# Loading the key and value weights from the Activation queue in state_space, and a new order for the end of each attention batch on TensorE and VectorE

A Trainium2 kernel in raw Bass, reviewed for correctness before it was run.

## The reference

~~~python
import numpy as np
import jax
import jax.numpy as jnp
def _softmax(x, axis=-1):
    return jax.nn.softmax(x, axis=axis)
def _gelu(x):
    return jax.nn.gelu(x, approximate=True)
def _silu(x):
    return jax.nn.silu(x)
def _sigmoid(x):
    return jax.nn.sigmoid(x)
def _layernorm(x, axis=-1, eps=1e-05):
    m = jnp.mean(x, axis=axis, keepdims=True)
    v = jnp.var(x, axis=axis, keepdims=True)
    return (x - m) / jnp.sqrt(v + eps)
def _scatter_add(tgt, idx, src, axis=0):
    return tgt.at[idx].add(src)
def _segment_sum(src, seg, n):
    return jax.ops.segment_sum(src, seg, n)
kernel_name = 'mk_decoder_preln_d1_seqx_r2_47a5e5'
def setup_inputs(seed: int=0):
    np.random.seed(seed)
    _w = jnp.asarray
    def _rec_inputs():
        import jax
        import jax.numpy as jnp
        _rk = jax.random.key(seed)
        x = -0.0003929 + 0.9999 * jax.random.normal(jax.random.fold_in(_rk, 1), (8, 224, 512), jnp.float32)
        _lenS = 224 - jax.random.randint(jax.random.fold_in(_rk, 7), (8,), 0, max(1, 224 // 4) + 1, jnp.int32)
        _lenS2 = 750 - jax.random.randint(jax.random.fold_in(_rk, 8), (8,), 0, max(1, 750 // 4) + 1, jnp.int32)
        _ctx_512P = jax.random.normal(jax.random.fold_in(_rk, 11), (8, 16, 256), jnp.float32)
        _ctx_512c = jax.random.dirichlet(jax.random.fold_in(_rk, 511), 0.3 * jnp.ones((16,), jnp.float32), (8, 750))
        _ctx_512t = jnp.einsum('bsk,bkd->bsd', _ctx_512c, _ctx_512P)
        _ctx_512t = _ctx_512t * jax.lax.rsqrt(jnp.mean(jnp.square(_ctx_512t)) + 1e-12) * 0.953939
        ctx_512 = -1.39393e-06 + 0.999914 * (_ctx_512t + 0.3 * jax.random.normal(jax.random.fold_in(_rk, 611), (8, 750, 256), jnp.float32))
        return (x, ctx_512)
    x, ctx_512 = _rec_inputs()
    def _L0_attn_setup():
        import jax, jax.numpy as jnp
        import numpy as np
        D_CONV = 4
        DT_RANK = 64
        D_STATE = 16
        def silu(v):
            return v * jax.nn.sigmoid(v)
        key = jax.random.key(seed)
        ks = jax.random.split(key, 10)
        B, L, d_model, d_inner = (2, 1024, 512, 1024)
        def nrm(k, shape, scale):
            return jax.random.normal(k, shape, dtype=jnp.float32) * scale
        A = jnp.tile(jnp.arange(1, D_STATE + 1, dtype=jnp.float32), (d_inner, 1))
        return {'x': nrm(ks[0], (B, L, d_model), 1.0), 'W_in': nrm(ks[1], (d_model, 2 * d_inner), d_model ** (-0.5)), 'conv_w': nrm(ks[2], (d_inner, D_CONV), D_CONV ** (-0.5)), 'conv_b': nrm(ks[3], (d_inner,), 0.02), 'W_x': nrm(ks[4], (d_inner, DT_RANK + 2 * D_STATE), d_inner ** (-0.5)), 'W_dt': nrm(ks[5], (DT_RANK, d_inner), DT_RANK ** (-0.5)), 'b_dt': nrm(ks[6], (d_inner,), 0.02), 'A_log': jnp.log(A), 'D': jnp.ones((d_inner,), dtype=jnp.float32), 'W_out': nrm(ks[7], (d_inner, d_model), d_inner ** (-0.5))}
    _L0_attn_all = _L0_attn_setup()
    _L0_attn_in = {k: v for k, v in _L0_attn_all.items() if k in ('W_in', 'conv_w', 'conv_b', 'W_x', 'W_dt', 'b_dt', 'A_log', 'D', 'W_out')}
    del _L0_attn_all
    def _L0_xattn_setup():
        import jax, jax.numpy as jnp
        import numpy as np
        HEADS = 16
        D_MODEL = 512
        IMG_MODEL = 256
        D_K = D_MODEL // HEADS
        key = jax.random.key(seed)
        ks = jax.random.split(key, 12)
        B, LQ, LKV = (8, 1024, 512)
        s_dm = 1.0 / np.sqrt(D_MODEL)
        s_im = 1.0 / np.sqrt(IMG_MODEL)
        return {'q': jax.random.normal(ks[0], (B, LQ, D_MODEL), jnp.float32), 'k': jax.random.normal(ks[1], (B, LKV, IMG_MODEL), jnp.float32), 'v': jax.random.normal(ks[2], (B, LKV, IMG_MODEL), jnp.float32), 'Wq': jax.random.normal(ks[3], (D_MODEL, D_MODEL), jnp.float32) * s_dm, 'bq': jnp.zeros((D_MODEL,), jnp.float32), 'Wk': jax.random.normal(ks[4], (IMG_MODEL, D_MODEL), jnp.float32) * s_im, 'bk': jnp.zeros((D_MODEL,), jnp.float32), 'Wv': jax.random.normal(ks[5], (IMG_MODEL, D_MODEL), jnp.float32) * s_im, 'bv': jnp.zeros((D_MODEL,), jnp.float32), 'Wo': jax.random.normal(ks[6], (D_MODEL, D_MODEL), jnp.float32) * s_dm, 'bo': jnp.zeros((D_MODEL,), jnp.float32)}
    _L0_xattn_all = _L0_xattn_setup()
    _L0_xattn_in = {k: v for k, v in _L0_xattn_all.items() if k in ('Wq', 'bq', 'Wk', 'bk', 'Wv', 'bv', 'Wo', 'bo')}
    del _L0_xattn_all
    def _L0_ffn_setup():
        import jax, jax.numpy as jnp
        import numpy as np
        key = jax.random.key(seed)
        ks = jax.random.split(key, 6)
        B, L, D, E = (4, 1024, 512, 4)
        H = 4 * D
        x = jax.random.normal(ks[0], (B, L, D), dtype=jnp.float32)
        rW1 = jax.random.normal(ks[1], (D, 2 * D), dtype=jnp.float32) * (2.0 / D) ** 0.5
        rb1 = jnp.zeros((2 * D,), dtype=jnp.float32)
        rW2 = jax.random.normal(ks[2], (2 * D, E), dtype=jnp.float32) * (2.0 / (2 * D)) ** 0.5
        rb2 = jnp.zeros((E,), dtype=jnp.float32)
        We1 = jax.random.normal(ks[3], (E, D, H), dtype=jnp.float32) * (2.0 / D) ** 0.5
        be1 = jnp.zeros((E, H), dtype=jnp.float32)
        We2 = jax.random.normal(ks[4], (E, H, D), dtype=jnp.float32) * (2.0 / H) ** 0.5
        be2 = jnp.zeros((E, D), dtype=jnp.float32)
        return {'x': x, 'rW1': rW1, 'rb1': rb1, 'rW2': rW2, 'rb2': rb2, 'We1': We1, 'be1': be1, 'We2': We2, 'be2': be2}
    _L0_ffn_all = _L0_ffn_setup()
    _L0_ffn_in = {k: v for k, v in _L0_ffn_all.items() if k in ('rW1', 'rb1', 'rW2', 'rb2', 'We1', 'be1', 'We2', 'be2')}
    del _L0_ffn_all
    return {'x': x, 'ctx_512': ctx_512, 'L0_attn_W_in': _L0_attn_in['W_in'], 'L0_attn_conv_w': _L0_attn_in['conv_w'], 'L0_attn_conv_b': _L0_attn_in['conv_b'], 'L0_attn_W_x': _L0_attn_in['W_x'], 'L0_attn_W_dt': _L0_attn_in['W_dt'], 'L0_attn_b_dt': _L0_attn_in['b_dt'], 'L0_attn_A_log': _L0_attn_in['A_log'], 'L0_attn_D': _L0_attn_in['D'], 'L0_attn_W_out': _L0_attn_in['W_out'], 'L0_xattn_Wq': _L0_xattn_in['Wq'], 'L0_xattn_bq': _L0_xattn_in['bq'], 'L0_xattn_Wk': _L0_xattn_in['Wk'], 'L0_xattn_bk': _L0_xattn_in['bk'], 'L0_xattn_Wv': _L0_xattn_in['Wv'], 'L0_xattn_bv': _L0_xattn_in['bv'], 'L0_xattn_Wo': _L0_xattn_in['Wo'], 'L0_xattn_bo': _L0_xattn_in['bo'], 'L0_ffn_rW1': _L0_ffn_in['rW1'], 'L0_ffn_rb1': _L0_ffn_in['rb1'], 'L0_ffn_rW2': _L0_ffn_in['rW2'], 'L0_ffn_rb2': _L0_ffn_in['rb2'], 'L0_ffn_We1': _L0_ffn_in['We1'], 'L0_ffn_be1': _L0_ffn_in['be1'], 'L0_ffn_We2': _L0_ffn_in['We2'], 'L0_ffn_be2': _L0_ffn_in['be2']}
def reference(x, ctx_512, L0_attn_W_in, L0_attn_conv_w, L0_attn_conv_b, L0_attn_W_x, L0_attn_W_dt, L0_attn_b_dt, L0_attn_A_log, L0_attn_D, L0_attn_W_out, L0_xattn_Wq, L0_xattn_bq, L0_xattn_Wk, L0_xattn_bk, L0_xattn_Wv, L0_xattn_bv, L0_xattn_Wo, L0_xattn_bo, L0_ffn_rW1, L0_ffn_rb1, L0_ffn_rW2, L0_ffn_rb2, L0_ffn_We1, L0_ffn_be1, L0_ffn_We2, L0_ffn_be2):
    import jax
    import jax.numpy as jnp
    def _L0_attn_ref(x, W_in, conv_w, conv_b, W_x, W_dt, b_dt, A_log, D, W_out):
        import jax, jax.numpy as jnp
        import numpy as np
        D_CONV = 4
        DT_RANK = 64
        D_STATE = 16
        def silu(v):
            return v * jax.nn.sigmoid(v)
        B, L, _ = x.shape
        d_inner = W_dt.shape[1]
        xz = x @ W_in
        xb, z = jnp.split(xz, 2, axis=-1)
        xp = jnp.pad(xb, ((0, 0), (D_CONV - 1, 0), (0, 0)))
        xc = sum((xp[:, k:k + L, :] * conv_w[:, k] for k in range(D_CONV))) + conv_b
        xb = silu(xc)
        x_dbl = xb @ W_x
        dt_low, Bm, Cm = jnp.split(x_dbl, [DT_RANK, DT_RANK + D_STATE], axis=-1)
        dt = jax.nn.softplus(dt_low @ W_dt + b_dt)
        A = -jnp.exp(A_log)
        def step(h, inp):
            dt_t, B_t, C_t, x_t = inp
            dA = jnp.exp(A * dt_t[..., None])
            h = h * dA + (x_t * dt_t)[..., None] * B_t[:, None, :]
            y = jnp.einsum('bdn,bn->bd', h, C_t)
            return (h, y)
        xs = (dt.swapaxes(0, 1), Bm.swapaxes(0, 1), Cm.swapaxes(0, 1), xb.swapaxes(0, 1))
        h0 = jnp.zeros((B, d_inner, D_STATE), dtype=x.dtype)
        _, ys = jax.lax.scan(step, h0, xs)
        y = ys.swapaxes(0, 1) + xb * D
        out = y * silu(z)
        return out @ W_out
    def _L0_xattn_ref(q, k, v, Wq, bq, Wk, bk, Wv, bv, Wo, bo):
        import jax, jax.numpy as jnp
        import numpy as np
        HEADS = 16
        D_MODEL = 512
        IMG_MODEL = 256
        D_K = D_MODEL // HEADS
        B, LQ, _ = q.shape
        LKV = k.shape[1]
        qh = (q @ Wq + bq).reshape(B, LQ, HEADS, D_K).transpose(0, 2, 1, 3)
        kh = (k @ Wk + bk).reshape(B, LKV, HEADS, D_K).transpose(0, 2, 1, 3)
        vh = (v @ Wv + bv).reshape(B, LKV, HEADS, D_K).transpose(0, 2, 1, 3)
        scale = 1.0 / np.sqrt(D_K)
        scores = jnp.einsum('bhqd,bhkd->bhqk', qh, kh) * scale
        attn = jax.nn.softmax(scores, axis=-1)
        out = jnp.einsum('bhqk,bhkd->bhqd', attn, vh)
        concat = out.transpose(0, 2, 1, 3).reshape(B, LQ, D_MODEL)
        return concat @ Wo + bo
    def _L0_ffn_ref(x, rW1, rb1, rW2, rb2, We1, be1, We2, be2):
        import jax, jax.numpy as jnp
        import numpy as np
        E = We1.shape[0]
        top_k = min(2, E)
        rh = jax.nn.gelu(x @ rW1 + rb1, approximate=False)
        router_logits = rh @ rW2 + rb2
        router_probs = jax.nn.softmax(router_logits, axis=-1)
        expert_weights, expert_indices = jax.lax.top_k(router_probs, top_k)
        one_hot = jax.nn.one_hot(expert_indices, E, dtype=x.dtype)
        token_mask = one_hot.sum(axis=2)
        combine_w = (one_hot * expert_weights[..., None]).sum(axis=2)
        out = jnp.zeros_like(x)
        for e in range(E):
            xi = x * token_mask[..., e:e + 1]
            h = jax.nn.gelu(xi @ We1[e] + be1[e], approximate=False)
            yo = h @ We2[e] + be2[e]
            out = out + yo * combine_w[..., e:e + 1]
        return out
    x = x + _L0_attn_ref(_layernorm(x, axis=-1), L0_attn_W_in, L0_attn_conv_w, L0_attn_conv_b, L0_attn_W_x, L0_attn_W_dt, L0_attn_b_dt, L0_attn_A_log, L0_attn_D, L0_attn_W_out)
    x = x + _L0_xattn_ref(_layernorm(x, axis=-1), ctx_512, ctx_512, L0_xattn_Wq, L0_xattn_bq, L0_xattn_Wk, L0_xattn_bk, L0_xattn_Wv, L0_xattn_bv, L0_xattn_Wo, L0_xattn_bo)
    x = x + _L0_ffn_ref(_layernorm(x, axis=-1), L0_ffn_rW1, L0_ffn_rb1, L0_ffn_rW2, L0_ffn_rb2, L0_ffn_We1, L0_ffn_be1, L0_ffn_We2, L0_ffn_be2)
    return x
_drawn_inputs = setup_inputs
def setup_inputs(seed=0):
    import zlib
    import numpy as np
    out = dict(_drawn_inputs(seed))
    spreads = {'L0_attn_D': (1.0, 0.2),
     'L0_xattn_bq': (0.0, 0.286),
     'L0_xattn_bk': (0.0, 2.0),
     'L0_xattn_bv': (0.0, 0.1),
     'L0_xattn_bo': (0.0, 0.1),
     'L0_ffn_rb1': (0.0, 0.1),
     'L0_ffn_rb2': (0.0, 0.1),
     'L0_ffn_be1': (0.0, 0.1),
     'L0_ffn_be2': (0.0, 0.1)}
    factors = {'L0_attn_b_dt': 5.519, 'L0_attn_conv_b': 2.842}
    for name, (base, spread) in spreads.items():
        noise = np.random.default_rng([zlib.crc32(name.encode()), seed]).standard_normal(out[name].shape)
        drawn = base * np.exp(spread * noise) if base else spread * noise
        out[name] = jnp.asarray(drawn.astype(out[name].dtype))
    for name, factor in factors.items():
        out[name] = (out[name] * factor).astype(out[name].dtype)
    return out
~~~

## The kernel before

This version passed the check below.

Parts that the change does not touch are left out, as marked.

~~~python
from contextlib import ExitStack
import concourse.bass as bass
from concourse import mybir
F32 = mybir.dt.float32
F32R = mybir.dt.float32r
I32 = mybir.dt.int32
U32 = mybir.dt.uint32
ALU = mybir.AluOpType
ACT = mybir.ActivationFunctionType
AX = mybir.AxisListType
P = 128
EPS = 1e-5
B, L, DM = 8, 224, 512
T = B * L
TT = 112
NT = T // TT
KC = DM // P
DI = 1024
CC = DI // P
TAPS = 4
R, NS = 64, 16
XR = R + 2 * NS
GB = 2
G = B // GB
GL = GB * L
HS = NS // 2
HBUF, DBUF = 4, 2
UB_FREE = 3
CTX, CD = 750, 256
CT = 125
NC = CTX // CT
CK = CD // P
HEADS, DK = 16, 32
HALF = CTX // 2
RH = 1024
RC = RH // P
E, H = 4, 2048
HC = H // P
SLOTS = T
GT = 2 * P
EG = SLOTS // GT
XS = (E * SLOTS // 512 + 1) * 512
def mamba_in(nc, x, W_in, conv_w, conv_b, W_x, W_dt, b_dt, ident_in, xb_d, z_d, dt_d, u_d, bc_d, xs_d):
    ctx = ExitStack()
    sems = []
    with ctx:
        def sb(name, shape, dt=F32):
            return ctx.enter_context(nc.sbuf_tensor("a_" + name, shape, dt))
        def sem(name):
            sems.append(nc.alloc_semaphore(name="a_" + name))
# ... lines 51 to 72 left out
        ps = ctx.enter_context(nc.psum_tensor("a_ps", [P, 8, 512], F32))
        loaded = sem("loaded")
        x_loaded = [sem(f"x_loaded{g}") for g in range(G)]
        w_in_loaded = [sem("xb_w_loaded"), sem("z_w_loaded")]
        stats_done, mv_done, var_done, std_done, rstd_done = (sem(n) for n in ("stats", "mv", "var", "std", "rstd"))
# ... lines 78 to 87 left out
        N_LOADS = 7
# ... lines 89 to 91 left out
        def _(sp):
            sp.sem_inc(z_stored, 1)
            x_v = x.rearrange("b (u p) d -> p (b u) d", p=TT)
            for g in range(G):
                sp.dma_start(x_sb[:, 4 * g:4 * g + 4], x_v[:, 4 * g:4 * g + 4]).then_inc(x_loaded[g], 16)
            sp.dma_start(ident[:], ident_in).then_inc(loaded, 16)
            sp.dma_start(cw[:], conv_w.rearrange("(c p) k -> p c k", p=P)).then_inc(loaded, 16)
# ... lines 99 to 129 left out
        def _(pool):
# ... lines 131 to 140 left out
            for g in range(G):
                pool.wait_ge(x_loaded[g], 16)
            for half in range(2):
                split(0, half)
# ... lines 145 to 157 left out
        def _(dve):
            nc.vector.memset(xpad[:, :, 0:TAPS - 1], 0.0).then_inc(pad_zeroed, 1)
            for i in range(NT):
                if i % 4 == 0:
                    dve.wait_ge(x_loaded[i // 4], 16)
                nc.vector.bn_stats(st[:, i], x_sb[:, i]).then_inc(stats_done, 1)
            for i in range(NT):
# ... lines 165 to 297 left out
def state_space(nc, A_log, D, ident_in, xb_d, z_d, dt_d, u_d, bc_d, y_d, ctxT_in, Wk, bk, Wv, kh_d, kl_d, v_d):
    ctx = ExitStack()
    with ctx:
        def sb(name, shape, dt=F32):
            return ctx.enter_context(nc.sbuf_tensor("s_" + name, shape, dt))
        def sem(name):
            return ctx.enter_context(nc.semaphore("s_" + name))
        ident = sb("ident", [P, P])
        A = sb("A", [P, CC, NS])
        Dv = sb("D", [P, CC])
        Bc = sb("Bc", [P, NS, GL])
        Cc = sb("Cc", [P, 2, NS, GL])
        decay = sb("decay", [P, DBUF, HS, GL])
        h = sb("h", [P, HBUF, HS, GL])
        early = sb("early", [P, 2, 2, GL])
        late = sb("late", [P, 2, 2, GL])
        wk, wv, bkc = sb("wk", [P, CK, DM]), sb("wv", [P, CK, DM]), sb("bkc", [P, KC])
        cxT = sb("cxT", [P, CK, CTX])
        kh, kl = sb("kh", [P, CTX], F32R), sb("kl", [P, CTX], F32R)
        v = sb("v", [CT, 2, DM])
        ps = ctx.enter_context(nc.psum_tensor("s_ps", [P, 2, 512], F32))
        kps = ctx.enter_context(nc.psum_tensor("s_kps", [P, 2, 2, 512], F32))
        vps = ctx.enter_context(nc.psum_tensor("s_vps", [P, 2, 512], F32))
        consts = sem("consts")
        a_step, a_done = sem("a_step"), sem("a_done")
        b_loaded = [sem("b_loaded0"), sem("b_loaded1")]
        c_loaded = [sem("c_loaded0"), sem("c_loaded1")]
        early_loaded = [sem("early_loaded0"), sem("early_loaded1")]
        late_loaded = [sem("late_loaded0"), sem("late_loaded1")]
        y_stored = [sem("y_stored0"), sem("y_stored1")]
        edge_done = sem("edge_done")
        decay_done, ub_done, scan_done, hc_done, sum_done, y1_done, y_done = (
            sem(n) for n in ("decay_done", "ub_done", "scan_done", "hc_done", "sum_done", "y1_done", "y_done"))
        ctx_loaded, kv_free, k_mm, v_mm, k_done, k_split, v_done, kh_stored, kl_stored = (
            sem(n) for n in ("ctx_loaded", "kv_free", "k_mm", "v_mm", "k_done", "k_split", "v_done", "kh_stored", "kl_stored"))
        v_stored = [sem("v_stored0"), sem("v_stored1")]
        V_TILES = [(0, 1), (2, 3), (4,), (5,)]
        block = ctx.enter_context(nc.Block())
        def batch(gg, pair, c):
            return gg * (2 * GB) + (GB * pair + c // 4)
        UNITS = 2 * CC
# ... lines 339 to 344 left out
                pair = pair - 1
            return t[:, bass.ds(gg * (2 * GL) + pair * GL, GL)]
        def behind(eng, gg, pair, c, body):
            if c >= 0 or pair > 0 or gg is LAST:
                body(gg, pair, c)
            else:
                with eng.If(gg > 0):
                    body(nc.s_assert_within(gg, 1, LAST - 1, skip_runtime_bounds_check_because="the branch is for gg > 0"),
                         pair, c)
        LAST = G // 2
        def wait_slot(eng, loaded, gg, pair, c, dmas):
            eng.wait_ge(loaded[c % 2], gg * (16 * dmas * CC) + 16 * dmas * ((pair * CC + c) // 2 + 1))
        @block.sync
        def _(sp):
            sp.dma_start(ident[:], ident_in).then_inc(consts, 16)
            sp.dma_start(A[:], A_log.rearrange("(c p) n -> p c n", p=P)).then_inc(consts, 16)
            sp.dma_start(Dv[:], D).then_inc(consts, 16)
            sp.dma_start(wk[:], Wk.rearrange("(k p) n -> p k n", p=P)).then_inc(consts, 16)
            sp.dma_start(wv[:], Wv.rearrange("(k p) n -> p k n", p=P)).then_inc(consts, 16)
            sp.dma_start(bkc[:], bk).then_inc(consts, 16)
            with sp.Fori(0, G // 2) as gg:
                for pair in range(2):
                    for c in range(CC):
                        sp.wait_ge(decay_done, unit(gg, pair, 2 * c + 1))
                        sp.wait_ge(ub_done, unit(gg, pair, 2 * c + 1))
                        for j, src in enumerate((dt_d, u_d)):
                            sp.dma_start(early[:, c % 2, j], cols(src[c], gg, pair)).then_inc(early_loaded[c % 2], 16)
                        if c == 0:
                            for s in range(2):
                                sp.wait_ge(ub_done, unit(gg, pair, UB_FREE - 1 + s))
                                sp.dma_start(Bc[:, s * HS:(s + 1) * HS], cols(bc_d[s * HS:(s + 1) * HS], gg, pair).partition_broadcast(P)
                                             ).then_inc(b_loaded[s], 16)
                        if c % 4 == 0:
                            b = batch(gg, pair, c)
                            sp.wait_ge(kv_free, b + 1)
                            sp.dma_start(cxT[:], ctxT_in[bass.ds(b, 1)].rearrange("a (k p) t -> p (a k) t", p=P)).then_inc(ctx_loaded, 16)
        @block.gpsimd
        def _(pool):
            nc.gpsimd.sem_inc(ub_done, UB_FREE)
            with pool.Fori(0, G // 2) as gg:
                for pair in range(2):
                    for c in range(CC):
                        wait_slot(pool, early_loaded, gg, pair, c, 2)
                        for s in range(2):
                            if c == 0:
                                pool.wait_ge(b_loaded[s], gg * 32 + pair * 16 + 16)
                            pool.wait_ge(sum_done, unit(gg, pair, 2 * c + s + 1))
                            u = early[:, c % 2, 1].unsqueeze(1).to_broadcast([P, HS, GL])
                            nc.gpsimd.tensor_tensor(h[:, (2 * c + s) % HBUF], Bc[:, s * HS:(s + 1) * HS], u,
                                                    ALU.mult).then_inc(ub_done, 1)
        @block.scalar
        def _(act):
            act.sem_inc(decay_done, UB_FREE)
            for s in (kh_stored, kl_stored, *v_stored, *y_stored, k_done, v_done):
                act.sem_inc(s, 1)
            act.wait_ge(consts, 96)
            nc.scalar.activation(A[:], A[:], ACT.Exp).then_inc(a_step, 1)
            act.wait_ge(a_step, 1)
            nc.scalar.activation(A[:], A[:], ACT.Copy, scale=-1.0).then_inc(a_done, 1)
            act.wait_ge(a_done, 1)
            def store(gg, pair, c):
                act.wait_ge(y_done, chunk(gg, pair, c + 3))
                act.dma_start(cols(y_d[c % CC], gg, pair, c), late[:, c % 2, 0]).then_inc(y_stored[c % 2], 16)
            def keys_values(gg, pair, c):
                b, q = batch(gg, pair, c), c % 4
                act.wait_ge(k_mm, b * KC + (q + 1))
                act.wait_ge(kh_stored, b * (16 * KC) + (16 * q + 1))
                act.wait_ge(k_split, b * KC + (q + 2))
                nc.scalar.activation(kh[:].rearrange("p (a c) -> p a c", a=2), kps[:, c % 2, :, 0:HALF], ACT.Identity,
                                     bias=bkc[:, q:q + 1]).then_inc(k_done, 1)
                for i in V_TILES[q]:
                    act.wait_ge(v_mm, b * NC + (i + 1))
                    act.wait_ge(v_stored[i % 2], b * (16 * NC // 2) + (16 * (i // 2) + 1))
                    nc.scalar.activation(v[:, i % 2], vps[0:CT, i % 2], ACT.Copy).then_inc(v_done, 1)
                act.wait_ge(k_done, b * KC + (q + 2))
                act.dma_start(kh_d[bass.ds(b, 1), q].rearrange("a p t -> (a p) t"), kh[:].bitcast(F32)).then_inc(kh_stored, 16)
                for i in V_TILES[q]:
                    act.wait_ge(v_done, b * NC + (i + 2))
# ... lines 423 to 457 left out
        def _(dve):
# ... lines 459 to 461 left out
                xb = late[:, c % 2, 0]
                nc.vector.scalar_tensor_tensor(out=xb, in0=xb, scalar=Dv[:, c % CC:c % CC + 1],
                                               in1=ps[:, c % 2, 0:GL], op0=ALU.mult, op1=ALU.add).then_inc(y1_done, 1)
                dve.wait_ge(y1_done, chunk(gg, pair, c + 3))
                nc.vector.tensor_tensor(xb, xb, late[:, c % 2, 1], ALU.mult).then_inc(y_done, 1)
            def low_keys(gg, pair, c):
                b, q = batch(gg, pair, c), c % 4
                dve.wait_ge(k_done, b * KC + (q + 2))
                dve.wait_ge(kl_stored, b * (16 * KC) + (16 * q + 1))
                nc.vector.scalar_tensor_tensor(out=kl[:].rearrange("p (a c) -> p a c", a=2), in0=kps[:, c % 2, :, 0:HALF],
                                               scalar=bkc[:, q:q + 1], in1=kh[:].bitcast(F32).rearrange("p (a c) -> p a c", a=2),
                                               op0=ALU.add, op1=ALU.subtract).then_inc(k_split, 1)
            dve.sem_inc(scan_done, DBUF)
            dve.sem_inc(hc_done, UNITS + 1)
            dve.sem_inc(y1_done, 2)
            dve.sem_inc(y_done, 2)
            dve.sem_inc(k_split, 2)
            dve.wait_ge(consts, 96)
            with dve.Fori(0, G // 2) as gg:
                for pair in range(2):
                    for n in range(UNITS):
                        c, s, buf = n // 2, n % 2, n % HBUF
                        dve.wait_ge(decay_done, unit(gg, pair, n + 1 + UB_FREE))
                        nc.vector.memset(decay[:, s].rearrange("p n (b t) -> p (n b) t", b=GB)[:, :, 0:1],
                                         0.0).then_inc(edge_done, 1)
                        dve.wait_ge(edge_done, unit(gg, pair, n + 1))
                        dve.wait_ge(ub_done, unit(gg, pair, n + 1 + UB_FREE))
                        hv = h[:, buf].rearrange("p n t -> p (n t)")
                        nc.vector.tensor_tensor_scan(hv, decay[:, s].rearrange("p n t -> p (n t)"), hv, 0.0,
                                                     ALU.mult, ALU.add).then_inc(scan_done, 1)
                        dve.wait_ge(scan_done, unit(gg, pair, n + 1 + DBUF))
                        if n == 0:
                            dve.wait_ge(c_loaded[pair], gg * 16 + 16)
                        nc.vector.tensor_tensor(h[:, buf], h[:, buf], Cc[:, pair, s * HS:(s + 1) * HS],
                                                ALU.mult).then_inc(hc_done, 1)
                        if s == 0:
                            behind(dve, gg, pair, c - 1, outputs)
                        if s == 1:
                            low_keys(gg, pair, c)
            outputs(LAST, 0, -1)
        @block.tensor
        def _(pe):
            pe.sem_inc(sum_done, HBUF)
            pe.sem_inc(kv_free, 1)
            pe.wait_ge(consts, 96)
            with pe.Fori(0, G // 2) as gg:
                for pair in range(2):
                    for c in range(CC):
                        b, q = batch(gg, pair, c), c % 4
                        pe.wait_ge(ctx_loaded, b * 16 + 16)
                        pe.wait_ge(k_split, b * KC + (q + 1))
                        for a in range(2):
                            for k in range(CK):
                                ins = nc.tensor.matmul(kps[:, c % 2, a, 0:HALF], wk[:, k, q * P:(q + 1) * P],
                                                       cxT[:, k, a * HALF:(a + 1) * HALF], start=(k == 0), stop=(k == CK - 1))
                        ins.then_inc(k_mm, 1)
                        for i in V_TILES[q]:
                            pe.wait_ge(v_done, b * NC + max(i, 1))
                            for k in range(CK):
                                ins = nc.tensor.matmul(vps[0:CT, i % 2], cxT[:, k, i * CT:(i + 1) * CT], wv[:, k],
                                                       start=(k == 0), stop=(k == CK - 1))
                            ins.then_inc(v_mm, 1)
# ... lines 524 to 533 left out
def attention(nc, x, kh_d, kl_d, v_d, y_d, W_out, Wq, bq, bv, Wo, bo, rW1, rb1, rW2, rb2, ident_in,
              x2_d, xn_d, logits_d):
    ctx = ExitStack()
    TURN_AT = (0, 2)
    HIDDEN_AT = tuple(range(4, 4 + 3 * RC, 3))
    PV_BANK = 7
    PARTS = ((0, kh_d), (1, kl_d), (2, kh_d))
    EVEN = HALF + 1
    ITEMS = 2 * HEADS
    with ctx:
        def sb(name, shape, dt=F32):
            return ctx.enter_context(nc.sbuf_tensor("t_" + name, shape, dt))
        def sem(name):
            return ctx.enter_context(nc.semaphore("t_" + name))
# ... lines 548 to 560 left out
        x1b = sb("x1b", [TT, 2, DM])
        xn = [sb("xn1", [TT, 2, DM]), sb("xn2", [TT, 2, DM])]
        xnT = [sb("xnT1", [P, KC, L]), sb("xnT2", [P, KC, L])]
        probs = sb("probs", [TT, 3, CTX])
# ... lines 565 to 568 left out
        st, mv, rstd = sb("st", [TT, 4, 6]), sb("mv", [TT, 4, 2]), sb("rstd", [TT, 2, 2])
        nmax, rsum, rinv = sb("nmax", [TT, ITEMS]), sb("rsum", [TT, ITEMS]), sb("rinv", [TT, ITEMS])
        ps = ctx.enter_context(nc.psum_tensor("t_ps", [P, 8, 512], F32))
        S = {n: sem(n) for n in (
            "w_out w_q w_rest g_loaded x_loaded out_mm x1_done x2_done stat1 stat2 stat_seen mv1 mv2 var1 var2 "
            "std1 std2 rstd1 rstd2 xn1 xn2 xn1_mm xn2_mm xn1T xn2T "
            "q_mm q_full q_high q_low q_done q_moved score_mm max_done exp_done rinv_done norm_done turn_mm turn_done "
            "pv_mm o_done wo_mm x1b_done x2_stored xn_stored rh_mm rh_pre rh_done lg_mm lg_done lg_stored").split()}
        k_loaded = [sem(f"k_loaded{j}") for j in range(KC)]
        v_loaded = [sem(f"v_loaded{j}") for j in range(KC)]
        N_OUT, N_Q, N_REST = 2, 3, 6
# ... lines 580 to 589 left out
        def _(sp):
            start(sp, "w_out w_q w_rest g_loaded x_loaded x2_stored xn_stored")
            def rows(w):
                return w.rearrange("(k p) n -> p k n", p=P)
            def loads(b, used):
# ... lines 595 to 597 left out
                if used is not None:
                    wait(sp, "x1_done", used * 2)
                sp.dma_start(xt[:], x[bass.ds(b, 1)].rearrange("a (u p) d -> p (a u) d", p=TT)).then_inc(S["x_loaded"], 16)
            def load_heads(b, used, j):
                if used is not None or j >= 2:
                    wait(sp, "score_mm", (0 if used is None else used * ITEMS) + 8 * j - 8)
                for part, src in PARTS:
                    sp.dma_start(k3[part * DK:part * DK + DK, j % 2].bitcast(F32),
# ... lines 606 to 650 left out
        def _(pool):
            start(pool, "x1b_done")
            wait(pool, "w_rest", 16 * N_REST)
            with pool.Fori(0, B) as b:
                for u in range(2):
                    wait(pool, "x1_done", b * 2 + u + 1)
                    wait(pool, "x2_done", b * 2)
                    nc.gpsimd.tensor_tensor(x1b[:, u], xr[0][:, u], bor[0:TT], ALU.add).then_inc(S["x1b_done"], 1)
        @block.vector
        def _(dve):
            start(dve, "x1_done x2_done stat1 stat2 stat_seen mv1 mv2 var1 var2 rstd1 rstd2 xn1 xn2 q_full q_high q_low q_done "
                       "max_done rinv_done norm_done o_done rh_pre lg_done")
            def norm(b, w):
# ... lines 664 to 700 left out
            def negative_max(b, n):
                wait(dve, "score_mm", b * ITEMS + n + 1)
                nc.vector.tensor_reduce(nmax[:, n:n + 1], item_scores(n), AX.XY, ALU.max,
                                        negate=True).then_inc(S["max_done"], 1)
            def normalise(b, n):
                wait(dve, "exp_done", b * ITEMS + n + 1)
                nc.vector.reciprocal(rinv[:, n:n + 1], rsum[:, n:n + 1]).then_inc(S["rinv_done"], 1)
                wait(dve, "rinv_done", b * ITEMS + n + 1)
                nc.vector.tensor_scalar(probs[:, n % 3], probs[:, n % 3], rinv[:, n:n + 1], None,
                                        ALU.mult).then_inc(S["norm_done"], 1)
            def outputs(b, j):
                wait(dve, "pv_mm", b * KC + j + 1)
                nc.vector.tensor_scalar(oT[:, j], ps[:, PV_BANK, 0:L], bvc[:, j:j + 1], None, ALU.add).then_inc(S["o_done"], 1)
            def logits(b):
                wait(dve, "lg_mm", b * 2 + 2)
                for u in range(2):
                    nc.vector.tensor_tensor(lg[:, bass.ds(b, 1), u].rearrange("p a e -> p (a e)") if not isinstance(b, int) else lg[:, b, u],
                                            ps[0:TT, PV_BANK, u * E:(u + 1) * E], rb2r[0:TT], ALU.add).then_inc(S["lg_done"], 1)
            def hidden(b, c, bank):
                if c == 0:
                    wait(dve, "lg_mm", b * 2)
                wait(dve, "rh_mm", b * RC + c + 1)
                nc.vector.tensor_scalar(rh[:, c], ps[:, bank, 0:L], rb1c[:, c:c + 1], None, ALU.add).then_inc(S["rh_pre"], 1)
            def projected(b):
                wait(dve, "x_loaded", b * 16 + 16)
                wait(dve, "xn1", b * 2)
                wait(dve, "x1b_done", b * 2)
                for u in range(2):
                    wait(dve, "out_mm", b * 2 + u + 1)
                    nc.vector.tensor_tensor(xr[0][:, u], ps[0:TT, u], xt[:, u], ALU.add).then_inc(S["x1_done"], 1)
            def opening(b):
                for j in range(KC):
                    wait(dve, "q_mm", b * KC + j + 1)
                    wait(dve, "q_low", b * KC)
                    nc.vector.tensor_scalar(qf[:, j], ps[:, 4 + j % 2, 0:L], bqc[:, j:j + 1], float(DK) ** -0.5,
                                            ALU.add, ALU.mult).then_inc(S["q_full"], 1)
                queries(b, 0, range(4))
                negative_max(b, 0)
            def batch(b, first=False, second=False, last=False):
                for n in range(ITEMS):
                    if n + 1 < ITEMS:
                        negative_max(b, n + 1)
                    normalise(b, n)
                    if n % 8 < 4 and n < ITEMS - 8:
                        queries(b, n // 8 + 1, [n % 8])
                    if n >= 8 and n % 8 == 4:
                        outputs(b, n // 8 - 1)
                    if not first and not second and n == 1:
                        logits(b - 2)
                    if not first and n - 2 in HIDDEN_AT:
                        hidden(b - 1, HIDDEN_AT.index(n - 2), 6)
                if not last:
                    projected(b + 1)
                outputs(b, KC - 1)
                if not last:
                    norm(b + 1, 0)
                wait(dve, "x2_stored", b * 16)
                for u in range(2):
                    wait(dve, "wo_mm", b * 2 + u + 1)
                    wait(dve, "x1b_done", b * 2 + u + 1)
                    nc.vector.tensor_tensor(xr[1][:, u], ps[0:TT, 4 + u], x1b[:, u], ALU.add).then_inc(S["x2_done"], 1)
                norm(b, 1)
                if not last:
                    opening(b + 1)
            wait(dve, "w_q", 16 * N_Q)
            projected(0)
            norm(0, 0)
            opening(0)
            batch(0, first=True)
            wait(dve, "w_rest", 16 * N_REST)
            batch(1, second=True)
            with dve.Fori(2, B - 1) as b:
                batch(b)
            batch(B - 1, last=True)
            logits(B - 2)
            for c in range(RC):
                hidden(B - 1, c, c % 4)
            logits(B - 1)
        @block.scalar
        def _(act):
            start(act, "q_moved std1 std2 xn1T xn2T exp_done turn_done rh_done")
            def deviation(b, w):
                wait(act, f"var{w + 1}", b + 1)
# ... lines 784 to 800 left out
            def exponentials(b, n):
                wait(act, "max_done", b * ITEMS + n + 1)
                wait(act, "turn_mm", b * ITEMS + max(n - 2, 0))
                nc.scalar.activation(probs[:, n % 3].rearrange("p (a c) -> p a c", a=2),
                                     item_scores(n), ACT.Exp, bias=nmax[:, n:n + 1],
                                     accum_out=rsum[:, n:n + 1]).then_inc(S["exp_done"], 1)
            def turned_probs(b, n):
                h, u = n // 2, n % 2
                j = h // 4
                wait(act, "turn_mm", b * ITEMS + n + 1)
                wait(act, "pv_mm", b * KC + max(j - 1, 0))
                nc.scalar.activation(pT[:, j % 2, h % 4, :, u * TT:(u + 1) * TT].rearrange("p (a i) t -> p a i t", a=2),
                                     ps[0:CT, 4:6, 0:3 * TT].rearrange("p a (i t) -> p a i t", i=3),
                                     ACT.Copy).then_inc(S["turn_done"], 1)
            def projected(b):
                deviation(b, 0)
                for u in range(2):
# ... lines 818 to 822 left out
            def batch(b, first=False, second=False, last=False):
                for n in range(ITEMS):
                    if n + 1 < ITEMS:
                        exponentials(b, n + 1)
                    if n >= 1:
                        turned_probs(b, n - 1)
                    if n % 8 in (2, 3) and n < ITEMS - 8:
                        low_queries(b, n // 8 + 1, [n % 8 - 2])
                    if not first and n in TURN_AT:
                        turned_norm(b - 1, 1, TURN_AT.index(n), 6)
                turned_probs(b, ITEMS - 1)
                if not last:
                    projected(b + 1)
                deviation(b, 1)
                if not first:
                    gelu(b - 1)
                if not last:
                    opening(b + 1)
            projected(0)
            wait(act, "w_out", 16 * N_OUT)
            opening(0)
# ... lines 844 to 853 left out
        def _(pe):
# ... lines 855 to 878 left out
            def scores(b, n):
                h, u = n // 2, n % 2
                if n % 8 == 0:
                    pe.wait_ge(k_loaded[h // 4], b * 48 + 48)
                    wait(pe, "q_done", b * KC + h // 4 + 1)
                    wait(pe, "q_moved", b * KC + h // 4 + 1)
                wait(pe, "exp_done", b * ITEMS + max(n - 1, 0))
                for a in range(2):
                    ins = nc.tensor.matmul(ps[0:TT, 2 * (n % 2) + a, 0:EVEN], q3[:, h, u * TT:(u + 1) * TT],
                                           k3[:, h // 4 % 2, h % 4, a * (CTX - EVEN):a * (CTX - EVEN) + EVEN], start=True, stop=True)
                ins.then_inc(S["score_mm"], 1)
            def turn_probs(b, n):
                wait(pe, "norm_done", b * ITEMS + n + 1)
                wait(pe, "turn_done", b * ITEMS + n)
                for i in range(NC):
                    ins = nc.tensor.transpose(ps[0:CT, 4 + i // 3, (i % 3) * TT:(i % 3 + 1) * TT],
                                              probs[:, n % 3, i * CT:(i + 1) * CT], ident[0:TT, 0:TT])
                ins.then_inc(S["turn_mm"], 1)
            def values(b, j):
                pe.wait_ge(v_loaded[j], b * 16 + 16)
                wait(pe, "turn_done", b * ITEMS + 8 * j + 8)
                wait(pe, "o_done", b * KC + j)
                for i in range(NC):
# ... lines 902 to 907 left out
            def project(b, u, first):
                if u == 0:
                    wait(pe, "g_loaded", b * 16 + 16)
                    if not first:
                        wait(pe, "exp_done", b * ITEMS - 1)
                for c in range(CC):
                    ins = nc.tensor.matmul(ps[0:TT, u], gT[:, c, u * TT:(u + 1) * TT], wout[:, c],
# ... lines 915 to 936 left out
            def batch(b, first=False, second=False, last=False):
                for n in range(ITEMS):
                    if n + 2 < ITEMS:
                        scores(b, n + 2)
                    if not first and n in TURN_AT:
                        u = TURN_AT.index(n)
                        if u == 1:
                            wait(pe, "xn2T", b * 2 - 1)
                        turn_norm(b - 1, 1, u, 6)
                    for half in range(2):
                        if not first and n - half in HIDDEN_AT:
                            hidden(b - 1, HIDDEN_AT.index(n - half), 6, [half])
                    if n >= 1:
                        turn_probs(b, n - 1)
                    if n >= 8 and n % 8 == 2:
                        if n // 8 == 1 and not first and not second:
                            wait(pe, "lg_done", b * 2 - 2)
                        values(b, n // 8 - 1)
                if not last:
                    project(b + 1, 0, False)
                turn_probs(b, ITEMS - 1)
                if not last:
                    project(b + 1, 1, False)
                values(b, KC - 1)
                if first:
                    wait(pe, "w_rest", 16 * N_REST)
                wait(pe, "o_done", b * KC + KC)
                for u in range(2):
                    for j in range(KC):
                        ins = nc.tensor.matmul(ps[0:TT, 4 + u], oT[:, j, u * TT:(u + 1) * TT], wo[:, j],
                                               start=(j == 0), stop=(j == KC - 1))
                    ins.then_inc(S["wo_mm"], 1)
                if not last:
                    opening(b + 1, None if first else b - 1)
            wait(pe, "w_out", 16 * N_OUT)
            for u in range(2):
                project(0, u, True)
            wait(pe, "w_q", 16 * N_Q)
            opening(0)
            batch(0, first=True)
            batch(1, second=True)
# ... lines 978 to 993 left out
def experts(nc, We1, be1, We2, be2, upper_in, ident_in, tile_starts_in, x2_d, xn_d, logits_d, xs_d, out):
    ctx = ExitStack()
    PAIRS = [(a, b) for a in range(E) for b in range(a + 1, E)]
    WG = 4
    CW = HC // WG
    GW = CW * P
    RING = 4
    AHEAD = 2
    HALVES = GT // P
    with ctx:
        def sb(name, shape, dt=F32):
            return ctx.enter_context(nc.sbuf_tensor("e_" + name, shape, dt))
        def sem(name):
            return ctx.enter_context(nc.semaphore("e_" + name))
# ... lines 1008 to 1023 left out
        count = sb("count", [1, E])
        tiles = sb("tiles", [1, 2, E + 1])
        tiles_i = sb("tiles_i", [1, 2, E + 1], I32)
        xt = sb("xt", [P, HALVES, DM])
# ... lines 1028 to 1031 left out
        ps = ctx.enter_context(nc.psum_tensor("e_ps", [P, 8, 512], F32))
        H_BANK, Y_BANK, X_BANK = 0, 4, 6
        xn = [part[0:TT, g].bitcast(F32) for part, g in ((w1l, 2), (w1l, 3), (w2l, 2), (w2l, 3))]
        back = [w1h[0:TT].bitcast(F32), w1l[0:TT].bitcast(F32)]
        S = {n: sem(n) for n in (
            "consts lg_loaded step ones_set exped n_loaded rank_mm slots_done tiles_done n_scattered "
            "w_high w_split_first w_split waited x_loaded x_mm x_high x_split h_mm h_done h_high h_split l2_mm y_done y_stored "
            "x2_loaded combined out_stored").split()}
        w_first = [sem(f"w_first{i}") for i in range(4)]
        w_loaded = [sem(f"w_loaded{i}") for i in range(4)]
        r_gathered = [sem(f"r_gathered{i}") for i in range(4)]
        FIRST = {n: 1 + HC for n in ("h_mm", "h_done", "h_high", "h_split", "l2_mm")}
# ... lines 1044 to 1049 left out
        N_CONST = 3
# ... lines 1051 to 1072 left out
        STEPS_TO_MASK = 5 + len(PAIRS) + E * (len(PAIRS) * 2 // E + 1)
# ... lines 1074 to 1082 left out
        def _(sp):
            start(sp, "lg_loaded consts x_loaded")
            sp.dma_start(lg[:].rearrange("p (b u) e -> p b u e", u=2), logits_d.rearrange("b p u e -> p b u e")).then_inc(S["lg_loaded"], 16)
            for dst, src in ((upper[:], upper_in), (starts[:], tile_starts_in)):
                sp.dma_start(dst, src).then_inc(S["lg_loaded"], 16)
            for dst, src in ((ident[:], ident_in), (b1[:], be1)):
                sp.dma_start(dst, src).then_inc(S["consts"], 16)
            for g in range(4):
                sp.dma_start(xn[g].rearrange("p (b u) d -> p b u d", u=2), xn_v[g]).then_inc(S["n_loaded"], 16)
            for n in range(4):
                weights(sp, n)
            for n in range(4, 8):
                sp.wait_ge(S["w_split_first"], n - 3)
                weights(sp, n)
            sp.dma_start(b2[:], be2.partition_broadcast(P)).then_inc(S["consts"], 16)
            wait(sp, "tiles_done", 1)
            sp.wait_ge(S["n_scattered"], 32 * NT)
            for e in range(E):
                def load(row, t):
                    wait(sp, "x_mm", t)
                    sp.dma_start(xt[:], xs_v[bass.ds(row, 1)].rearrange("a p h d -> (a p) h d")).then_inc(S["x_loaded"], 16)
                expert_tiles(sp, e, lambda t: load(e * EG, t), lambda i, n, t: load(i + (e * EG + 1), t + 1))
            sp.wait_ge(S["w_split"], 2 * WG * E)
# ... lines 1106 to 1156 left out
        def _(dve):
# ... lines 1158 to 1192 left out
            FAR = float(E * SLOTS)
# ... lines 1194 to 1203 left out
            then(v.tensor_reduce(count[:], taken[:], AX.X, ALU.add))
            then(v.memset(tiles[:], 0.0))
            then(v.tensor_copy(tiles[:, 0, 0:E], count[:]))
            for e in range(E):
                then(v.tensor_tensor(tiles[:, 1, e + 1:e + 2], tiles[:, 1, e:e + 1], count[:, e:e + 1], ALU.add))
            v.tensor_copy(tiles_i[:], tiles[:]).then_inc(S["tiles_done"], 1)
            for n in range(4):
                high, low = parts(n)
# ... lines 1212 to 1214 left out
            for k in range(2):
                then(v.tensor_tensor(eq[:], slot[:], over_e(choice[:, k]), ALU.is_equal))
                then(v.tensor_tensor(eq[:], eq[:], pm[:], ALU.mult))
                then(v.tensor_reduce(gate[:, k], eq[:], AX.X, ALU.add))
            wait(dve, "consts", 16 * N_CONST)
            wait(dve, "tiles_done", 1)
            for e in range(E):
# ... lines 1222 to 1251 left out
        def _(act):
# ... lines 1253 to 1255 left out
            for n in range(2 * WG):
                wait_weights(act, n)
                nc.scalar.activation(parts(n)[0], stage[:, n % 4], ACT.Copy).then_inc(S["w_high"], 1)
            wait(act, "consts", 16 * N_CONST)
            wait(act, "tiles_done", 1)
            for e in range(E):
# ... lines 1262 to 1280 left out
        def _(pe):
# ... lines 1282 to 1287 left out
            ins.then_inc(S["rank_mm"], 1)
            wait(pe, "consts", 16 * N_CONST)
            wait(pe, "tiles_done", 1)
            def products(out, stationary, moving, first, last):
# ... lines 1292 to 1295 left out
            for e in range(E):
                def tokens(t):
                    pe.wait_ge(S["x_loaded"], 16 * t + 17)
                    wait(pe, "x_split", 2 * t)
                    for q in range(KC):
# ... lines 1301 to 1333 left out
def decoder(nc, a, out):
    def scratch(name, shape):
        return nc.dram_tensor(name, shape, F32, kind="Internal").ap()
# ... lines 1337 to 1344 left out
    state_space(nc, a[s + "A_log"], a[s + "D"], a["identity"], xb_d, z_d, dt_d, u_d, bc_d, y_d,
                a["ctxT"], a[t + "Wk"], a[t + "bk"], a[t + "Wv"], kh_d, kl_d, v_d)
    attention(nc, a["x"], kh_d, kl_d, v_d, y_d, a[s + "W_out"], a[t + "Wq"], a[t + "bq"], a[t + "bv"], a[t + "Wo"], a[t + "bo"], a[f + "rW1"], a[f + "rb1"], a[f + "rW2"], a[f + "rb2"],
              a["identity"], x2_d, xn_d, logits_d)
    experts(nc, a[f + "We1"], a[f + "be1"], a[f + "We2"], a[f + "be2"], a["upper"], a["identity"], a["tile_starts"],
            x2_d, xn_d, logits_d, xs_d, out)
_INS = ["x", "ctx_512"] + ["L0_attn_" + n for n in ("W_in", "conv_w", "conv_b", "W_x", "W_dt", "b_dt", "A_log", "D", "W_out")] \
    + ["L0_xattn_" + n for n in ("Wq", "bq", "Wk", "bk", "Wv", "bv", "Wo", "bo")] \
    + ["L0_ffn_" + n for n in ("rW1", "rb1", "rW2", "rb2", "We1", "be1", "We2", "be2")]
_COLUMNS = ["L0_attn_conv_b", "L0_attn_b_dt", "L0_attn_D", "L0_xattn_bq", "L0_xattn_bk", "L0_xattn_bv", "L0_ffn_rb1", "L0_ffn_be1"]
def kernel(**inputs):
# ... lines 1356 to 1367 left out
    a = {name: nc.dram_tensor("in_" + name, v.shape, F32, kind="ExternalInput").ap() for name, v in arrays.items()}
    out = nc.dram_tensor("out", (B, L, DM), F32, kind="ExternalOutput").ap()
# ... lines 1370 to 1373 left out
~~~

## The change

In `state_space` the two large weight loads, `wk` and `wv`, leave the SP queue and are issued from the Activation queue with their own semaphore `kv_weights`. Of the small constants `bkc`, and SP's first loop loads, then no longer queue behind them, and only TensorE waits for the weights. In `attention` the end of a batch is reordered: the last item's transposes come first, and the next batch's two projection tiles are placed around the last `values` product. They fill TensorE's time while ScalarE copies the transposed probabilities and VectorE evacuates the result. VectorE's `projected` takes a list of tiles so that it follows the same order.

~~~diff
--- before.py
+++ after.py
@@ -317,9 +317,9 @@
         v = sb("v", [CT, 2, DM])
         ps = ctx.enter_context(nc.psum_tensor("s_ps", [P, 2, 512], F32))
         kps = ctx.enter_context(nc.psum_tensor("s_kps", [P, 2, 2, 512], F32))
         vps = ctx.enter_context(nc.psum_tensor("s_vps", [P, 2, 512], F32))
-        consts = sem("consts")
+        consts, kv_weights = sem("consts"), sem("kv_weights")
         a_step, a_done = sem("a_step"), sem("a_done")
         b_loaded = [sem("b_loaded0"), sem("b_loaded1")]
         c_loaded = [sem("c_loaded0"), sem("c_loaded1")]
         early_loaded = [sem("early_loaded0"), sem("early_loaded1")]
@@ -358,10 +358,8 @@
         def _(sp):
             sp.dma_start(ident[:], ident_in).then_inc(consts, 16)
             sp.dma_start(A[:], A_log.rearrange("(c p) n -> p c n", p=P)).then_inc(consts, 16)
             sp.dma_start(Dv[:], D).then_inc(consts, 16)
-            sp.dma_start(wk[:], Wk.rearrange("(k p) n -> p k n", p=P)).then_inc(consts, 16)
-            sp.dma_start(wv[:], Wv.rearrange("(k p) n -> p k n", p=P)).then_inc(consts, 16)
             sp.dma_start(bkc[:], bk).then_inc(consts, 16)
             with sp.Fori(0, G // 2) as gg:
                 for pair in range(2):
                     for c in range(CC):
@@ -396,13 +394,15 @@
         def _(act):
             act.sem_inc(decay_done, UB_FREE)
             for s in (kh_stored, kl_stored, *v_stored, *y_stored, k_done, v_done):
                 act.sem_inc(s, 1)
-            act.wait_ge(consts, 96)
+            act.wait_ge(consts, 64)
             nc.scalar.activation(A[:], A[:], ACT.Exp).then_inc(a_step, 1)
             act.wait_ge(a_step, 1)
             nc.scalar.activation(A[:], A[:], ACT.Copy, scale=-1.0).then_inc(a_done, 1)
             act.wait_ge(a_done, 1)
+            act.dma_start(wk[:], Wk.rearrange("(k p) n -> p k n", p=P)).then_inc(kv_weights, 16)
+            act.dma_start(wv[:], Wv.rearrange("(k p) n -> p k n", p=P)).then_inc(kv_weights, 16)
             def store(gg, pair, c):
                 act.wait_ge(y_done, chunk(gg, pair, c + 3))
                 act.dma_start(cols(y_d[c % CC], gg, pair, c), late[:, c % 2, 0]).then_inc(y_stored[c % 2], 16)
             def keys_values(gg, pair, c):
@@ -475,9 +475,9 @@
             dve.sem_inc(hc_done, UNITS + 1)
             dve.sem_inc(y1_done, 2)
             dve.sem_inc(y_done, 2)
             dve.sem_inc(k_split, 2)
-            dve.wait_ge(consts, 96)
+            dve.wait_ge(consts, 64)
             with dve.Fori(0, G // 2) as gg:
                 for pair in range(2):
                     for n in range(UNITS):
                         c, s, buf = n // 2, n % 2, n % HBUF
@@ -502,9 +502,10 @@
         @block.tensor
         def _(pe):
             pe.sem_inc(sum_done, HBUF)
             pe.sem_inc(kv_free, 1)
-            pe.wait_ge(consts, 96)
+            pe.wait_ge(consts, 64)
+            pe.wait_ge(kv_weights, 32)
             with pe.Fori(0, G // 2) as gg:
                 for pair in range(2):
                     for c in range(CC):
                         b, q = batch(gg, pair, c), c % 4
@@ -720,13 +721,14 @@
                 if c == 0:
                     wait(dve, "lg_mm", b * 2)
                 wait(dve, "rh_mm", b * RC + c + 1)
                 nc.vector.tensor_scalar(rh[:, c], ps[:, bank, 0:L], rb1c[:, c:c + 1], None, ALU.add).then_inc(S["rh_pre"], 1)
-            def projected(b):
-                wait(dve, "x_loaded", b * 16 + 16)
-                wait(dve, "xn1", b * 2)
-                wait(dve, "x1b_done", b * 2)
-                for u in range(2):
+            def projected(b, tiles):
+                for u in tiles:
+                    if u == 0:
+                        wait(dve, "x_loaded", b * 16 + 16)
+                        wait(dve, "xn1", b * 2)
+                        wait(dve, "x1b_done", b * 2)
                     wait(dve, "out_mm", b * 2 + u + 1)
                     nc.vector.tensor_tensor(xr[0][:, u], ps[0:TT, u], xt[:, u], ALU.add).then_inc(S["x1_done"], 1)
             def opening(b):
                 for j in range(KC):
@@ -749,11 +751,12 @@
                         logits(b - 2)
                     if not first and n - 2 in HIDDEN_AT:
                         hidden(b - 1, HIDDEN_AT.index(n - 2), 6)
                 if not last:
-                    projected(b + 1)
+                    projected(b + 1, [0])
                 outputs(b, KC - 1)
                 if not last:
+                    projected(b + 1, [1])
                     norm(b + 1, 0)
                 wait(dve, "x2_stored", b * 16)
                 for u in range(2):
                     wait(dve, "wo_mm", b * 2 + u + 1)
@@ -762,9 +765,9 @@
                 norm(b, 1)
                 if not last:
                     opening(b + 1)
             wait(dve, "w_q", 16 * N_Q)
-            projected(0)
+            projected(0, range(2))
             norm(0, 0)
             opening(0)
             batch(0, first=True)
             wait(dve, "w_rest", 16 * N_REST)
@@ -951,14 +954,14 @@
                     if n >= 8 and n % 8 == 2:
                         if n // 8 == 1 and not first and not second:
                             wait(pe, "lg_done", b * 2 - 2)
                         values(b, n // 8 - 1)
+                turn_probs(b, ITEMS - 1)
                 if not last:
                     project(b + 1, 0, False)
-                turn_probs(b, ITEMS - 1)
+                values(b, KC - 1)
                 if not last:
                     project(b + 1, 1, False)
-                values(b, KC - 1)
                 if first:
                     wait(pe, "w_rest", 16 * N_REST)
                 wait(pe, "o_done", b * KC + KC)
                 for u in range(2):
~~~

## The check

The check is the build for the chip, then a run in the instruction-level simulator with its race detector on. The run must end, and the outputs must be finite and agree with the reference within bounds. The ways it can end:

A. it passes
B. a data race: two accesses to the same memory (SBUF, PSUM or DRAM) that nothing orders, a PSUM bank conflict among them
C. a semaphore race: a wait that different increments can meet, or an increment or clear that is not ordered with a wait and can change what the wait sees
D. deadlock or hang: instructions wait on each other for ever, whether the build finds the cycle, the simulator stops, or the run times out
E. NaN or inf turns up in an output or on the way
F. wrong values: finite, but they differ from the reference by more than the check allows
G. a read of memory that was never written or still holds another tile's data, or an access out of bounds
H. the build refuses the kernel: no space, an operand or instruction that the hardware rules do not allow, or a check of the builder such as low-precision accumulation
I. the chip stops the program with an error

## The review, before the run

**Constants in `state_space`.** Four DMAs remain on `consts` (ident, A, Dv, bkc), so the full count is 64. The three visible waits, on ScalarE, VectorE and TensorE, all moved from 96 to 64. A wait for 64 needs all four DMAs, so no partial count can meet it. A forgotten 96 in an omitted line would hang, but every engine shown with such a wait has been changed.

**Weights.** Two DMAs add 16 each to `kv_weights`, and `pe.wait_ge(kv_weights, 32)` needs both. Only TensorE's matmuls read `wk` and `wv` in the code shown. ScalarE issues the loads after `consts`, `a_step` and `a_done`, none of which depends on TensorE, so there is no cycle. ScalarE has already waited for DMAs that SP issued in this phase. Its writes to the `wk` bytes are therefore ordered after the previous phase at least as well as SP's were. `bkc` stays in `consts`, which ScalarE and VectorE both wait for.

**TensorE order at the end of a batch.** It is now `turn_probs(b, 31)`, `project(b+1, 0)`, `values(b, 3)`, `project(b+1, 1)`, then the `wo` products.
- `turn_probs(b, 31)` needs `norm_done` 32b+32 and `turn_done` 32b+31. VectorE's loop and ScalarE's n=31 trip supply these, and neither needs a projection.
- `project(b+1, 0)` waits for `exp_done` 32(b+1)-1, so item 30 has left banks 0 and 1. Item 31 uses banks 2 and 3. This one wait covers tile 1 as well, because TensorE runs in order.
- `values(b, 3)` needs `turn_done` 32b+32. ScalarE's `turned_probs(b, 31)` supplies it, and needs only `turn_mm` 32b+32 and `pv_mm` 4b+2.
- The `wo` products reuse banks 4 and 5. The `turn_done` wait inside `values` still precedes them.

**VectorE order.** It is tile 0, `outputs(b, 3)`, tile 1, `norm(b+1, 0)`. Its waits are `out_mm` 2(b+1)+1, `pv_mm` 4b+4, `out_mm` 2(b+1)+2. TensorE produces them in exactly that order, so the two engines cannot cross. Changing only one of the two sides would have been the danger.

**Guards on `xr[0]`.** `xn1` and `x1b_done` are waited for at u == 0 with counts that cover both tiles of the old batch. `x_loaded` covers the whole `xt`. Tile 1 always follows tile 0 on the same engine, so the guards hold. GpSimd waits for `x1_done` per tile, and SP's reload of `xt` waits for both.

**Lost implication.** Formerly `o_done` 4b+4 implied that both projection tiles had been read; now it implies only tile 0. The first visible reader of that count is the `wo` section, which touches banks 4 and 5. Scores of the next batch in banks 0 and 1 wait for `q_done`. VectorE increments it after tile 1 and `norm`. This is safe from the visible code.

**PSUM neighbours.** VectorE reading bank 0 overlaps TensorE writes to banks 7 and 1. VectorE reading bank 7 overlaps writes to bank 1. VectorE reading bank 1 can overlap `wo` writes to banks 4 and 5. These are different banks, and the Trainium skill's page "PSUM — Partial Sum Buffer" counts a collision only within one bank and quadrant. `o_done` still separates bank 7's read from its next use.

**First and last batch.** `projected(0, range(2))` keeps the old behaviour. In the last batch both projection pieces are skipped on both engines. ScalarE's own `projected(b)` is a separate closure and needs no new argument.

**Numerics and space.** Operands and accumulation order are unchanged, there is no new SBUF or PSUM, and one semaphore is added.

**Least trust.** SP's omitted program in `attention` deserves the least. `values(b, 3)` now precedes `project(b+1, 1)`, so a load of `v` for (b, 3) placed behind a wait for that projection would deadlock. The visible `x1_done` guard in `loads` uses `used * 2`, so the load for b+1 waits only for batch b's projection. That makes such a cycle improbable.

Chances: A 92%, B 2.5%, C 1%, D 2.5%, E 0.3%, F 0.7%, G 0.4%, H 0.5%, I 0.1%.

Forecast: A.

## The result

The version passed the check.

## Which parts matter

Each of these was run through the same check:

- the change without its part at lines 362 to 400 (from `sp.dma_start(wk[:], Wk.rearrange("(k p) n -> p k n", p=P)).then_inc(co`) of the kernel before: failed with a semaphore race ("SemaphoreRace: DVE (I-2539) waits for semaphore $100 s_consts >= 64, which can be met by SP (I-901) (incremented it to 16), SP (I-902) (incremented it to 32), SP (I-903) (incremented it to 48), SP (I-904) (incremented it to 64) and also by SP (I-903) (incremented it to 48), SP (I-904) (incremented it to 64), SP (I-905) (incremented it to 80), SP (I-906) (incremented it to 96): on hardware the wait may pass after either.")
- the change without its part at lines 405 to 479 (from `def store(gg, pair, c):`) of the kernel before: deadlocked ("DeadlockException: Deadlock detected! / simulate(): machine quiescent with 14 timeline(s) still parked — deadlock: /   core 0 I-1170: parked on SemWait { wait: SyncWait { sync_type: semaphore, id: 119, ant_name: Some("s_sum_done"), wait_mode: sem_ge_reg, wait_value: None, wait_reg: Some("Pool_tmp_1167") }, receive_overhead_ns: 35 }")

## Why

The version passes. Two runs with a part left out bear on `state_space`, and none bears on `attention`.

**`consts`.** After the change SP increments `consts` with four DMAs: ident, A, Dv and bkc. Each visible wait is `wait_ge(consts, 64)`, which is the full total, so all four must have landed. The first run decides how exact this must be. With the lines 362 to 400 part left out, SP keeps `wk` and `wv` on `consts` as well. Six increments reach 96, while VectorE still waits for 64. The detector refused this: the wait "can be met by SP (I-901) … SP (I-904)" and also by other increments of the same six. A wait below the total of DMAs in flight does not say which have landed. The page "DMA: Bandwidth & Descriptors" in the Trainium skill says the same of two DMAs in flight on one semaphore.

**`kv_weights`.** Two DMAs of 16 stand against `pe.wait_ge(kv_weights, 32)`, again the full total. Of the code shown, only TensorE reads `wk` and `wv`. ScalarE issues the loads after `consts`, `a_step` and `a_done`, none of which needs TensorE.

**Loads and waits move together.** The second run leaves out the part at lines 405 to 479, which holds ScalarE's two loads and VectorE's new 64. Two waits are then unmeetable. VectorE stands before its loop at `consts` 96, where only 64 arrives. TensorE stands before its loop at `kv_weights` 32, which nothing increments.

The one parked timeline printed is GpSimd's, on `s_sum_done`. It sits inside GpSimd's loop, at `pool.wait_ge(sum_done, unit(gg, pair, 2 * c + s + 1))`. TensorE gave that semaphore a start credit by `pe.sem_inc(sum_done, HBUF)`, 4, before it stopped. So GpSimd waits for TensorE, and TensorE waits for loads that do not exist. That TensorE's loop gives the later `sum_done` increments is inferred, since those lines are left out. By the code either missing piece would hang alone; the run removed both at once.

**End of the batch in `attention`.** TensorE now runs `turn_probs(b, 31)`, `project(b+1, 0)`, `values(b, 3)`, `project(b+1, 1)`, `wo`. VectorE runs tile 0, `outputs(b, 3)`, tile 1, `norm`. VectorE's waits, `out_mm` 2b+3, `pv_mm` 4b+4 and `out_mm` 2b+4, follow the order in which TensorE produces them.

- Banks 0 and 1: `wait(pe, "exp_done", b * ITEMS - 1)` at u == 0 covers both tiles.
- Bank 7: `values(b, 3)` waits for `o_done` 4b+3, which `outputs(b, 2)` gives at n = 28, inside VectorE's loop.
- Banks 4 and 5: `values(b, 3)` waits for `turn_done` 32b+32, and the `wo` products come later on the same engine.
- `xr[0]`: `wait(dve, "x1b_done", b * 2)` and `wait(dve, "xn1", b * 2)` at u == 0 also cover tile 1, which follows on the same engine.

Between `project(b+1, 0)` and `project(b+1, 1)` the visible TensorE waits name only counts VectorE and ScalarE reach without either projection, plus `v_loaded`. The first wait that needs `outputs(b, 3)` is `wait(pe, "o_done", b * KC + KC)`, after both projections.

**Not settled.** Most of SP's program in `attention` and the bodies of `turn_norm` and of TensorE's and ScalarE's `opening` are left out, so their part rests on the pass alone. Neither half of the reorder was run without the other. Whether the change is faster is not shown.

## On a chip

The pass covers this program's ordering and values in the simulator and says nothing of speed on a chip. The skill's "DMA: Bandwidth & Descriptors" page says that DMAs from SP and ACT share the same 16 engines and that issuing from several saves only issue time. How much sooner the small constants arrive is open.

## The review in hindsight

The forecast was right. The deciding steps were the counts: "Four DMAs remain on `consts`", "A wait for 64 needs all four DMAs", and two DMAs against `kv_weights` 32. The run with the two loads still on `consts` shows that a wait for 64 is a race once six DMAs add to that semaphore. The remark that "A forgotten 96 in an omitted line would hang" agrees with the second run, although that run also lacked the weight loads.

One sentence claims too much: "Changing only one of the two sides would have been the danger." By the visible lines no crossing follows.

With only TensorE reordered, it issues `values(b, 3)` after `o_done` 4b+3 and goes on to `project(b+1, 1)` without needing `outputs(b, 3)`. VectorE's old order is then served. With only VectorE reordered, TensorE's old order likewise reaches `values(b, 3)` without waiting for it, because `o_done` 4b+4 is waited for only afterwards. Listing TensorE's waits between the two projections would have shown a lost overlap rather than a hang. Neither case was run.

## What to carry to other kernels

When DMAs leave a semaphore that several loads share, recount the total of the DMAs that can be in flight together and check every wait on every engine against it. A wait below the total of DMAs in flight was refused as a semaphore race, and waits that nothing can meet deadlocked the kernel. When a load moves to another queue, move the DMA, its semaphore and each reader's wait as one change. In a hang report, follow the printed waiter back to the engine that should increment its semaphore, for the parked line shown may lie far from the missing increment.
